# A change to a kernel

A Trainium2 kernel in Tile. Each change is traced through the code before it is run; then its result is given, and at the end why.

## The inputs

The reference program's inputs, by name, type and shape:

~~~text
x: float32 [8, 112, 256]
ctx_512: float32 [8, 375, 128]
L0_attn_Wih_q: float32 [1024, 256]
L0_attn_Whh_q: float32 [1024, 256]
L0_attn_b_q: float32 [1024]
L0_attn_Wih_k: float32 [1024, 256]
L0_attn_Whh_k: float32 [1024, 256]
L0_attn_b_k: float32 [1024]
L0_attn_Wq1: float32 [64, 256]
L0_attn_bq1: float32 [64]
L0_attn_Wq2: float32 [1024, 64]
L0_attn_bq2: float32 [1024]
L0_attn_Wk1: float32 [64, 256]
L0_attn_bk1: float32 [64]
L0_attn_Wk2: float32 [256, 64]
L0_attn_bk2: float32 [256]
L0_attn_Wv: float32 [256, 256]
L0_attn_bv: float32 [256]
L0_attn_Wo: float32 [256, 1024]
L0_xattn_Wq: float32 [256, 256]
L0_xattn_bq: float32 [256]
L0_xattn_Wk: float32 [128, 256]
L0_xattn_bk: float32 [256]
L0_xattn_Wv: float32 [128, 256]
L0_xattn_bv: float32 [256]
L0_ffn_w_gate: int32 [768, 256]
L0_ffn_w_up: int32 [768, 256]
L0_ffn_w_down: int32 [256, 768]
L1_attn_Wq: float32 [256, 256]
L1_attn_bq: float32 [256]
L1_attn_Wk: float32 [256, 256]
L1_attn_bk: float32 [256]
L1_attn_Wv: float32 [256, 256]
L1_attn_bv: float32 [256]
L1_attn_Wo: float32 [256, 256]
L1_attn_bo: float32 [256]
L1_xattn_Wq: float32 [256, 256]
L1_xattn_bq: float32 [256]
L1_xattn_Wk: float32 [128, 256]
L1_xattn_bk: float32 [256]
L1_xattn_Wv: float32 [128, 256]
L1_xattn_bv: float32 [256]
L1_xattn_Wo: float32 [256, 256]
L1_xattn_bo: float32 [256]
L1_ffn_gate_w: float32 [9, 256]
L1_ffn_dyn_gate_w: float32 [8, 128, 256]
L1_ffn_dyn_up_w: float32 [8, 128, 256]
L1_ffn_dyn_down_w: float32 [8, 256, 128]
L1_ffn_sh_gate_w: float32 [1, 512, 256]
L1_ffn_sh_up_w: float32 [1, 512, 256]
L1_ffn_sh_down_w: float32 [1, 256, 512]
L2_attn_Wq: float32 [256, 1024]
L2_attn_Wk: float32 [256, 512]
L2_attn_Wv: float32 [256, 512]
L2_attn_Wo: float32 [1024, 256]
L2_xattn_ln1_g: float32 [256]
L2_xattn_ln1_b: float32 [256]
L2_xattn_ln2_g: float32 [256]
L2_xattn_ln2_b: float32 [256]
L2_xattn_a1_wq: float32 [16, 256, 32]
L2_xattn_a1_wk: float32 [16, 256, 32]
L2_xattn_a1_wv: float32 [16, 256, 32]
L2_xattn_a1_li1_w: float32 [512, 256]
L2_xattn_a1_li1_b: float32 [256]
L2_xattn_a1_lnx_g: float32 [256]
L2_xattn_a1_lnx_b: float32 [256]
L2_xattn_a1_lny_g: float32 [256]
L2_xattn_a1_lny_b: float32 [256]
L2_xattn_a1_ln3_g: float32 [256]
L2_xattn_a1_ln3_b: float32 [256]
L2_xattn_a1_li2_w: float32 [256, 1024]
L2_xattn_a1_li2_b: float32 [1024]
L2_xattn_a1_li3_w: float32 [1024, 256]
L2_xattn_a1_li3_b: float32 [256]
L2_xattn_a2_wq: float32 [16, 256, 32]
L2_xattn_a2_wk: float32 [16, 128, 32]
L2_xattn_a2_wv: float32 [16, 128, 32]
L2_xattn_a2_li1_w: float32 [512, 256]
L2_xattn_a2_li1_b: float32 [256]
L2_xattn_a2_lnx_g: float32 [256]
L2_xattn_a2_lnx_b: float32 [256]
L2_xattn_a2_lny_g: float32 [128]
L2_xattn_a2_lny_b: float32 [128]
L2_xattn_a2_ln3_g: float32 [256]
L2_xattn_a2_ln3_b: float32 [256]
L2_xattn_a2_li2_w: float32 [256, 1024]
L2_xattn_a2_li2_b: float32 [1024]
L2_xattn_a2_li3_w: float32 [1024, 256]
L2_xattn_a2_li3_b: float32 [256]
L2_ffn_w1_w: float32 [1024, 256]
L2_ffn_w1_s: float32 [1024]
L2_ffn_w2_w: float32 [1024, 256]
L2_ffn_w2_s: float32 [1024]
L2_ffn_h1_w: float32 [1024, 1024]
L2_ffn_h1_s: float32 [1024]
L2_ffn_h2_w: float32 [1024, 1024]
L2_ffn_h2_s: float32 [1024]
L2_ffn_w3_w: float32 [256, 1024]
L2_ffn_w3_s: float32 [256]
L3_attn_Wp: float32 [256, 40]
L3_attn_bp: float32 [40]
L3_attn_Wv: float32 [256, 256]
L3_attn_Wo: float32 [256, 256]
L3_xattn_Wq: float32 [256, 256]
L3_xattn_Wkv: float32 [512, 128]
L3_xattn_Wo: float32 [256, 256]
L3_ffn_gate_w: float32 [1024, 256]
L3_ffn_up_w: float32 [1024, 256]
L3_ffn_down_w: float32 [256, 1024]
L3_ffn_s_in: float32 [1]
L3_ffn_s_in_down: float32 [1]
~~~

## The kernel

This version passes the check below. Parts that the changes do not touch are left out, as marked.

~~~python
from contextlib import ExitStack
import numpy as np
import concourse.bass as bass
import concourse.tile as tile
from concourse import bass_isa, mybir
from concourse._compat import with_exitstack
F32 = mybir.dt.float32
I32 = mybir.dt.int32
BF16 = mybir.dt.bfloat16
AF = mybir.ActivationFunctionType
ALU = mybir.AluOpType
AX = mybir.AxisListType
ET = mybir.EngineType
PSUM = bass.MemoryType.PSUM
P = 128
S, NB, D = 112, 8, 256
# ... lines 17 to 107 left out
        cols = slice(512 * j, 512 * j + 512)
# ... lines 109 to 182 left out
def _constants():
# ... lines 184 to 192 left out
    pick = np.zeros((P, 16, 32), f32)
    for r in range(16):
        pick[16 * np.arange(8) + r, r, np.arange(8)] = 1
    sums = (np.arange(P)[:, None] == 32 * np.arange(4)[None, :] + 16).astype(f32)
    return [
# ... lines 198 to 205 left out
        ("pick", pick.reshape(P, 512)),
# ... lines 207 to 209 left out
def _lay(parts, cols=None):
    at, where = 0, {}
# ... lines 212 to 240 left out
        self.tiles, self.dead = [], 0
# ... lines 242 to 253 left out
        i, at, rows, cols = self.where[name]
# ... lines 255 to 257 left out
class _Kernel:
# ... lines 259 to 264 left out
        ring = ctx.enter_context(tc.tile_pool(name="ring", bufs=NBUF))
# ... lines 266 to 280 left out
    def c(self, name):
        at, rows, cols = self.cw[name]
        return self.cst[:rows, at : at + cols]
    def v(self, name, i=0):
        at, rows, _ = self.vw[name]
        return self.vec[:rows, at + i : at + i + 1]
    def t(self, pool, shape, tag, dt=F32):
        self.n += 1
        return pool.tile(shape, dt, tag=tag, name=f"{tag}_{self.n}")
# ... lines 290 to 318 left out
    def normalise(self, src, dst, rows=S, n=NB):
        mv, rs = self.stats(src, rows, n)
        for i in range(n):
            self.nc.vector.tensor_scalar(
                dst[:rows, i, :], src[:rows, i, :], mv[:rows, i, 0:1], rs[:, i : i + 1],
                ALU.subtract, ALU.mult,
# ... lines 325 to 352 left out
    def softmax_rows(self, sc, work, heads, scale, mask=None):
# ... lines 354 to 361 left out
        nc.vector.tensor_tensor(e, src, mx[:, :, None].to_broadcast([S, heads, S]), ALU.subtract)
        nc.scalar.activation(e, e, AF.Exp, scale=scale)
        return e
    def heads_T(self, e, work, ps, heads, mask=None):
        nc = self.nc
        tp = self.t(ps, [P, 512], "tr")
        for j in range(heads):
            nc.tensor.transpose(tp[:S, j * S : (j + 1) * S], e[:, j, :], self.ident[:S, :S])
        eT = self.t(work, [P, 4, S], "eT")[:S, :heads, :]
        src = tp[:S, : heads * S].rearrange("p (h s) -> p h s", h=heads)
        if mask is None:
            self.cp(eT, src)
        else:
            nc.vector.tensor_tensor(eT, src, mask[:, None, :].to_broadcast([S, heads, S]), ALU.mult)
        return eT
    def scores(self, ps, qk):
        sc = self.t(ps, [P, 512], "sc")
        for j, (q, k) in enumerate(qk):
            self.mm(sc[:S, j * S : (j + 1) * S], [(q, k)])
        return sc[:S, : len(qk) * S].rearrange("p (h t) -> p h t", h=len(qk))
    def out_T(self, o, work, ps, cols):
        n = cols // P
        oT = self.t(work, [P, n, S], "oT")
        for c0 in range(0, n, 4):
            m = min(4, n - c0)
            tp = self.t(ps, [P, 512], "tr")
            for j in range(m):
                c = c0 + j
                self.nc.tensor.transpose(
                    tp[:, j * S : (j + 1) * S], o[:S, c * P : (c + 1) * P], self.ident[:S, :S]
                )
            self.cp(oT[:, c0 : c0 + m, :], tp[:, : m * S].rearrange("p (c s) -> p c s", c=m))
        return [oT[:, c, :] for c in range(n)]
    def project(self, ps, b, o_T, wo):
        out = self.t(ps, [P, 512], "mm")[:S, :D]
        self.mm(out, [(o, wo[:, c, :]) for c, o in enumerate(o_T)])
        return out
    def self_psum(self, ctx):
        return ctx.enter_context(self.tc.tile_pool(name="ps_self", bufs=2, space=PSUM))
    def l0_attn(self):
        nc, tc, w = self.nc, self.tc, self.w
        with ExitStack() as outer:
            keep = outer.enter_context(tc.tile_pool(name="l0a", bufs=1))
            hs = self.t(keep, [P, S, 2, 2, NB], "hs")
            vv = self.t(keep, [P, NB, 4, 65], "vv")
            with tc.tile_pool(name="ps_l0a", bufs=2, space=PSUM) as ps:
                xs = self.t(keep, [P, 2, S // 16, NB, 16], "xs")
                self.ln_T_mm(ps, xs)
                self.lstm(hs, xs, ps)
                w.done("l0a_b_k")
                wv = w("l0a_wv", 2)
                nc.gpsimd.memset(vv[:S, :, :, 64:65], 1.0)
                bv = w("l0a_bv").rearrange("p (h d) -> p h d", h=4)
                for b in range(NB):
                    pm = self.t(ps, [P, 512], "mm")[:S, :D]
                    self.mm(pm, [(x, wv[:, k, :]) for k, x in enumerate(self.tokens(b))])
                    nc.vector.tensor_tensor(
                        vv[:S, b, :, :64], pm.rearrange("p (h d) -> p h d", h=4), bv[:S], ALU.add
                    )
            self.l0_attend(hs, vv)
        w.done("l0a_bv")
    def ln_T_mm(self, ps, xs):
        self.normalise(self.x, self.xn)
        for half in range(2):
            for kc in range(2):
                tp = self.t(ps, [P, 512], "mm")
                for j in range(HB):
                    self.nc.tensor.transpose(
                        tp[:, j * S : (j + 1) * S],
                        self.xn[:S, half * HB + j, kc * P : (kc + 1) * P],
                        self.ident[:S, :S],
                    )
                bs = slice(half * HB, (half + 1) * HB)
                self.nc.vector.tensor_copy(
                    xs[:, kc, :, bs, :].rearrange("p m b r -> p b m r"),
                    tp[:, :HT].rearrange("p (b m r) -> p b m r", b=HB, r=16),
                )
                self.nc.scalar.copy(self.xnT[:, kc, half * HT : (half + 1) * HT], tp[:, :HT])
    def lstm(self, hs, xs, ps0):
        nc, tc = self.nc, self.tc
        G = range(4)
# ... lines 443 to 459 stand in the diff
                    nc.tensor.matmul(
                        g[32 * j : 32 * j + lhsT.shape[1], :], lhsT, rhs[:, at : at + 128],
                        start=start, stop=stop, skip_group_check=True,
                    )
# ... lines 464 to 470 stand in the diff
                    inputs(0, l, slice(512 * half, 512 * half + 512))
            later = [
                (m, l, slice(128 * q, 128 * q + 128))
                for m in range(1, S // 16) for l in range(2) for q in range(8)
            ]
            with tc.manual_schedule(engines={ET.PE, ET.DVE, ET.Activation}):
                gs = [from_inputs(0, 0), None]
                hT = [None, None]
                for t in range(S):
                    for l in range(2):
                        for part, g in enumerate(gs[l]):
                            for c in range(2):
                                if t > 0:
                                    product(g, hT[l][:, c, :NB], whh[l][:, c, :], l, part, False, c == 1)
                        ga, gb = gs[l]
                        if t + l < S:
                            gs[1 - l] = from_inputs(t + l, 1 - l)
                        sg = self.t(work, [P, 4, 64], f"sg{l}")
                        flat = sg.rearrange("p g u -> p (g u)")
                        nc.scalar.activation(flat[:, :64], ga[:, :64], AF.Tanh)
                        nc.scalar.activation(flat[:, 64:128], ga[:, 64:], AF.Sigmoid)
                        nc.scalar.activation(flat[:, 128:192], gb[:, :64], AF.Sigmoid)
                        nc.scalar.activation(flat[:, 192:], gb[:, 64:], AF.Sigmoid)
                        gg, ig, fg, og = (sg[:, i, :] for i in range(4))
                        if t == 0:
                            nc.vector.tensor_tensor(cell[l], ig, gg, ALU.mult)
                        else:
                            tmp = self.t(work, [P, 64], f"tmp{l}")
                            nc.vector.tensor_tensor(tmp, ig, gg, ALU.mult)
                            nc.vector.tensor_tensor(cell[l], cell[l], fg, ALU.mult)
                            nc.vector.tensor_tensor(cell[l], cell[l], tmp, ALU.add)
                        cT, oT = (self.t(work, [P, 2, 32], f"{n}T{l}") for n in "co")
                        nc.vector.transpose(cT.rearrange("p c b -> p (c b)"), cell[l])
                        nc.vector.transpose(oT.rearrange("p c b -> p (c b)"), og)
                        th = self.t(work, [P, 2, NB], f"th{l}")
                        nc.scalar.activation(th, cT[:, :, :NB], AF.Tanh)
                        hT[l] = self.t(work, [P, 2, NB], f"hT{l}")
                        nc.vector.tensor_tensor(hT[l], oT[:, :, :NB], th, ALU.mult)
                        nc.gpsimd.tensor_copy(hs[:, t, l, :, :], hT[l])
                        if later and (l == 0 or t % 8 == 0):
                            inputs(*later.pop(0))
    def l0_attend(self, hs, vv):
        nc, tc, w = self.nc, self.tc, self.w
        wo = w("l0a_wo", 8)
        with ExitStack() as ctx:
            acts = ctx.enter_context(tc.tile_pool(name="l0a_q", bufs=1))
            work = ctx.enter_context(tc.tile_pool(name="l0a_w", bufs=2))
            ps = self.self_psum(ctx)
            for half in range(2):
                bs = slice(half * HB, (half + 1) * HB)
                hid = []
                for l, name in ((0, "q"), (1, "k")):
                    pm = self.t(ps, [P, 512], "mm")[:64, :HT]
                    w1 = w(f"l0a_w{name}1", 2)
                    self.mm(
                        pm,
                        [(w1[:, k, :], hs[:, :, l, k, bs].rearrange("p t b -> p b t")) for k in range(2)],
                    )
                    h = self.t(acts, [64, HT], f"hid{name}")
                    nc.scalar.activation(h, pm, AF.Relu, bias=self.v(f"l0a_b{name}1"))
                    hid.append(h)
                qT = self.t(acts, [P, 8, HT], "qT")
                kT = self.t(acts, [P, 2, HT], "kT")
                for out, h, n, name, scale in ((qT, hid[0], 8, "q", 0.125), (kT, hid[1], 2, "k", 1.0)):
                    w2 = w(f"l0a_w{name}2")
                    for c in range(n):
                        pm = self.t(ps, [P, 512], "mm")[:, :HT]
                        self.mm(pm, [(w2[:, c * P : (c + 1) * P], h)])
                        nc.vector.tensor_scalar(
                            out[:, c, :], pm, self.v(f"l0a_b{name}2", c), scale, ALU.add, ALU.mult
                        )
                for j in range(HB):
                    b = half * HB + j
                    cols = slice(j * S, (j + 1) * S)
                    o = self.t(work, [P, 16, 64], "o")
                    for g in range(4):
                        r = slice((g % 2) * 64, (g % 2) * 64 + 64)
                        sc = self.scores(
                            ps, [(qT[r, (g // 2) * 4 + i, cols], kT[r, g // 2, cols]) for i in range(4)]
                        )
                        e = self.softmax_rows(sc, work, 4, 1.0, self.c("causal"))
                        eT = self.heads_T(e, work, ps, 4)
                        av = self.t(ps, [P, 512], "av")[:S, :260]
                        for i in range(4):
                            self.mm(av[:, i * 65 : (i + 1) * 65], [(eT[:, i, :], vv[:S, b, g, :])])
                        self.divided(o[:S, g * 4 : g * 4 + 4, :], av.rearrange("p (h d) -> p h d", h=4), 64)
                    oT = self.out_T(o.rearrange("p h d -> p (h d)"), work, ps, 1024)
                    self.add_to_x(b, self.project(ps, b, oT, wo))
    def divided(self, out, av, hd, factor=None):
        nc = self.nc
        n = out.shape[1]
        ri = self.t(self.small, [P, 16], "ri")[:S, :n]
        nc.vector.reciprocal(ri, av[:, :, hd])
        if factor is not None:
            nc.vector.tensor_scalar(ri, ri, factor, None, ALU.mult)
        nc.vector.tensor_tensor(
            out, av[:, :, :hd], ri[:, :, None].to_broadcast([S, n, hd]), ALU.mult
        )
    def l0_xattn(self):
        nc, tc, w = self.nc, self.tc, self.w
        with ExitStack() as ctx:
            acts = ctx.enter_context(tc.tile_pool(name="l0x", bufs=1))
            work = ctx.enter_context(tc.tile_pool(name="l0x_w", bufs=2))
            ps = ctx.enter_context(tc.tile_pool(name="ps_l0x", bufs=2, space=PSUM))
            self.ln_T(ps)
            wq, wk, wv = w("l0x_wq", 2), w("l0x_wk"), w("l0x_wv")
            bv = w("l0x_bv")
            qT = self.t(acts, [P, 2, T], "qT")
            for half in range(2):
                cols = slice(half * HT, (half + 1) * HT)
                for c in range(2):
                    pm = self.t(ps, [P, 512], "mm")[:, :HT]
                    self.mm(pm, [(wq[:, k, c * P : (c + 1) * P], self.xnT[:, k, cols]) for k in range(2)])
                    nc.vector.tensor_scalar(qT[:, c, cols], pm, self.v("l0x_bq", c), None, ALU.add)
            for b in range(NB):
                cT = self.ctxT[:, b * CTX : (b + 1) * CTX]
                kT = self.t(work, [P, 2, CTX], "kT")
                for c in range(2):
                    pm = self.t(ps, [P, 512], "mm")[:, :CTX]
                    self.mm(pm, [(wk[:, c * P : (c + 1) * P], cT)])
                    nc.scalar.activation(kT[:, c, :], pm, AF.Identity, bias=self.v("l0x_bk", c))
                vb = self.t(work, [P, NCH, D], "vb")
                for c in range(NCH):
# ... lines 594 to 601 left out
                nc.scalar.activation(e, sc, AF.Exp, bias=nm)
# ... lines 603 to 781 left out
    def cross(self, name, cT, qsrc, wq, wk, wv, wo, hd, scale, finish, ctx, bq=None, bk=None, bv=None):
        nc, tc = self.nc, self.tc
        acts = ctx.enter_context(tc.tile_pool(name=f"{name}_q", bufs=1))
        work = ctx.enter_context(tc.tile_pool(name=f"{name}_w", bufs=2))
# ... lines 786 to 793 left out
        def key(b, c):
# ... lines 795 to 800 left out
            else:
                nc.scalar.activation(keys[b][:, c, :], pm, AF.Identity, bias=self.v(bk, c))
# ... lines 803 to 827 left out
        def exponent(b, c):
            if c == 0:
                sums[b] = self.t(self.small, [P, 16], "xsu")[:S]
            for j, sc in enumerate(es[b, c]):
# ... lines 832 to 835 left out
                nc.scalar.activation(e, sc, AF.Exp, bias=nm, accum_out=sums[b][:, at : at + 1])
# ... lines 837 to 985 left out
    def route(self, ps, pool):
# ... lines 987 to 1005 left out
        tt(pr, dyn, bc(m), ALU.subtract)
# ... lines 1007 to 1024 left out
        for r in range(4):
# ... lines 1026 to 1032 left out
            tt(ex, left, bc(top), ALU.subtract)
# ... lines 1034 to 1038 left out
            tt(num, bc(top), dyn, ALU.subtract)
# ... lines 1040 to 1059 left out
        mk, before = t3("mk", 9), t3("before")
# ... lines 1061 to 1078 left out
        tt(ml, ml, bc(m, 9), ALU.subtract)
# ... lines 1080 to 1144 left out
    def affine_rows(self, t, g, bias):
        for b in range(NB):
            self.nc.gpsimd.tensor_tensor(t[:S, b, :], t[:S, b, :], g[:S, :], ALU.mult)
            self.nc.gpsimd.tensor_tensor(t[:S, b, :], t[:S, b, :], bias[:S, :], ALU.add)
# ... lines 1149 to 1177 left out
    def attended(self, xo, x1, bias, b, ps):
        nc = self.nc
        nc.gpsimd.tensor_tensor(xo[:S, b, :], x1[:S, b, :], bias[:S, :], ALU.add)
# ... lines 1181 to 1313 left out
    def mha_mlp(self, pf, xo):
        nc, tc, w = self.nc, self.tc, self.w
        li2, li3, b3 = w(f"{pf}_li2", 2), w(f"{pf}_li3", 8), w(f"{pf}_li3_b")
        with ExitStack() as ctx:
# ... lines 1318 to 1321 left out
            for half in range(2):
                toks = slice(half * HT, (half + 1) * HT)
                hT = self.t(acts, [P, 8, HT], "hT")
                for c in range(8):
                    pm = self.t(ps, [P, 512], "mm")[:, :HT]
                    self.mm(pm, [(li2[:, k, c * P : (c + 1) * P], self.xnT[:, k, toks]) for k in range(2)])
                    nc.scalar.activation(hT[:, c, :], pm, AF.Gelu, bias=self.v(f"{pf}_li2_b", c))
# ... lines 1329 to 1515 left out
    def quantise(self, pool, src, dst, rows, n, gs, amax=None):
# ... lines 1517 to 1536 left out
        nc.vector.tensor_tensor(sc, sc, st, ALU.subtract)
# ... lines 1538 to 1547 left out
        nc.vector.tensor_tensor(a, a, m, ALU.subtract)
# ... lines 1549 to 1678 left out
~~~

## The check

Each version is built for the chip and then run in the instruction-level simulator with its race detector on. The run must end, and the outputs must be finite and agree with the reference within bounds. A version can fail by a data race, a semaphore race, a deadlock, NaN or inf, wrong values, a read of memory that it has not written, or a refusal by the build. The simulator fills memory that was never written with NaN and refuses most reads of bytes that still belong to an earlier tile. Tile gives a tile its slot at its first write; tiles of one tag take their slots in the order in which the code first writes them, while other ready work may be reordered; a deadlock over slots is found when the kernel is built.

## Change 1, to the kernel above

~~~diff
--- before.py
+++ after.py
@@ -443,17 +443,26 @@
         whh = [self.w("l0a_hh_q", 2), self.w("l0a_hh_k", 2)]
         wih = [self.w("l0a_ih_q", 2), self.w("l0a_ih_k", 2)]
         bias = [self.w("l0a_b_q"), self.w("l0a_b_k")]
-        pick = self.c("pick").rearrange("p (r m) -> p r m", r=16)
         with tc.tile_pool(name="ps_lstm", bufs=1, space=PSUM) as ps, tc.tile_pool(
             name="lstm", bufs=2
         ) as work, tc.tile_pool(name="lstm_c", bufs=1) as cpool:
-            xw = self.t(cpool, [P, 2, S // 16, 1024], "xw")
+            xws = {}
+            pick = self.t(cpool, [P, 16, 32], "pick", BF16)
+            nc.vector.tensor_copy(pick, self.c("pick").rearrange("p (r m) -> p r m", r=16))
             cell = [self.t(cpool, [P, 64], f"cell{l}") for l in range(2)]
             def inputs(m, l, cols):
                 pm = self.t(ps0, [P, 512], "mm")[:, : cols.stop - cols.start]
                 steps = [xs[:, k, m, :, :].rearrange("p b r -> p (b r)") for k in range(2)]
                 self.mm(pm, [(x, wih[l][:, k, cols]) for k, x in enumerate(steps)])
-                nc.vector.tensor_tensor(xw[:, l, m, cols], pm, bias[l][:, cols], ALU.add)
+                if (m, l) not in xws:
+                    xws[m, l] = self.t(work, [P, 3, 1024], f"xw{l}", BF16)
+                hi, mid, lo = (xws[m, l][:, i, cols] for i in range(3))
+                x = self.t(work, [P, 512], "x")[:, : cols.stop - cols.start]
+                nc.vector.tensor_tensor(x, pm, bias[l][:, cols], ALU.add)
+                nc.gpsimd.tensor_copy(hi, x)
+                nc.gpsimd.tensor_tensor(x, x, hi, ALU.subtract)
+                nc.gpsimd.tensor_copy(mid, x)
+                nc.gpsimd.tensor_tensor(lo, x, mid, ALU.subtract)
             def product(g, lhsT, rhs, l, part, start, stop):
                 for j in G:
                     at = 256 * j + 128 * part
@@ -464,7 +473,9 @@
             def from_inputs(t, l):
                 gs = [self.t(ps, [P, 512], f"g{l}{part}")[:, :128] for part in range(2)]
                 for part, g in enumerate(gs):
-                    product(g, pick[:, t % 16, :], xw[:, l, t // 16, :], l, part, True, t == 0)
+                    for i in range(3):
+                        xw = xws[t // 16, l][:, i, :]
+                        product(g, pick[:, t % 16, :], xw, l, part, i == 0, t == 0 and i == 2)
                 return gs
             for l in range(2):
                 for half in range(2):
~~~

### Trace

1. The diff, hunk by hunk.
 - `xw`, one fp32 tile of `[P, 2, 7, 1024]` in `cpool` (bufs=1), goes. A dict `xws` replaces it.
 - `pick` becomes a BF16 tile `[P, 16, 32]` in `cpool`, written by a DVE `tensor_copy` from the constant.
 - `inputs` creates `xws[m, l]` in `work` (bufs=2), tag `xw{l}`, `[P, 3, 1024]` BF16. It also creates a staging tile `x`, tag `x`, `[P, 512]` fp32, bufs=2. DVE writes `x`; four Pool operations then produce `hi`, `mid` and `lo`.
 - `from_inputs` runs three products per part, with start at `i == 0` and stop at `t == 0 and i == 2`.

2. Space. The old `xw` took 2*7*1024*4 = 57344 bytes per partition. The new tiles take 2 tags * 2 slots * 6144 = 24576, plus 2*2048 for `x`, plus 1024 for `pick`, which is 29696. The footprint shrinks.

3. Are the new operands legal? Pool touches only `x` and `xws`, both in SBUF; the PSUM read of `pm` stays on DVE. The pick matmul has both operands BF16, and the recurrent matmul keeps its own operands; both write fp32 PSUM. The output `g[32*j : 32*j+32, :]` starts at partition 0, 32, 64 or 96. Nothing is refused here.

4. Do the values survive? `hi` rounds x, `x - hi` is left in fp32, `mid` rounds that, and `lo` holds the rest. Three BF16 pieces carry about 24 bits. `pick` holds 0 and 1, exact in BF16. For each quadrant j, start is set on the first matmul only, and the following ones add into the same columns of that quadrant. That matches the has_written rule in the Trainium skill, "PSUM — Partial Sum Buffer". The values hold.

5. Are the bytes written before they are read? The prologue calls `inputs(0, l, ...)` for both l and both halves, so all 1024 columns of `xws[0, l]` are written. Later chunks come 128 columns at a time, 8 per (m, l), 16 per m. Counting pops through the end of step t: one per t at l=0, plus one at each t divisible by 8, so N(t) = t + 2 + floor(t/8). N(13) = 15 + 1 = 16, so m=1 is complete before t=16. The key `xws[1, l]` exists when read. The Pool chain on `x` (read, in-place subtract, read, read) is a dependency that Tile tracks, cross-core or otherwise.

6. Question: can two slots per `xw{l}` hold what is live? `xws[m, 0]` is last read by `from_inputs(16m+15, 0)`, issued at t = 16m+14, l=1. The first write of `xws[m+2, 0]` is the Pool copy `hi`, created at pop number 16(m+1)+1. It has to wait for the release of `xws[m, 0]`.
 - m+2 = 2: N(13)=16, so the pop comes at t=14, l=0. The last read of `xws[0, 0]` is at t=14, l=1. PE reaches it without the Pool result, so it resolves.
 - m+2 = 3: N(27) = 29+3 = 32, so the pop comes at t=28, l=0. The last read of `xws[1, 0]` is at t=30, l=1.
 - m+2 = 4: N(41) = 43+5 = 48, so the pop comes at t=42, l=0. The last read of `xws[2, 0]` is `from_inputs(47, 0)` at t=46, l=1.
 The producer runs ahead by two more steps each round. The old `xw` held all seven m at once, so this lead cost nothing.

7. Does the t=28 wait stall anything needed? Call the staging tiles xa (t=28), xb (t=29), xc (t=30). Pool cannot drain xa until `xws[1, 0]` is released. xb takes the second slot of tag `x`. xc, written by DVE at t=30, l=0, needs xa's slot, so DVE stops there. PE at t=30, l=1 needs `hT[1]` of t=29, already made, and the `g0*` banks, freed by the activations of t=30, l=0. It then issues `from_inputs(31, 0)`. That releases `xws[1, 0]`, Pool drains xa and DVE resumes. `hT[0]` of t=30 needs the Pool copy of `hT[0]` of t=28, which precedes the waiting copy. This round closes.

8. The t=42 round by the same steps. xa at t=42, xb at t=43, xc at t=44, all at l=0; no t in 42..44 is divisible by 8. xa's first reader is `nc.gpsimd.tensor_copy(hi, x)` into `xws[4, 0]`, which waits for `xws[2, 0]`. xc's write `nc.vector.tensor_tensor(x, pm, bias...)` waits for xa's slot. The section is under `tc.manual_schedule(engines={ET.PE, ET.DVE, ET.Activation})`, which names DVE and PE as held in written order, so DVE stops at t=44, l=0, after making `hT[0]` of t=44. PE goes through t=44, l=1 with `hT[1]` of t=43, then t=45, l=0. At t=45, l=1 it needs `hT[1]` of t=44, made by DVE behind the stopped add. PE halts two half-steps before t=46, l=1.

9. Does the cycle depend on DVE's order alone? Suppose DVE could pass the stopped add. The `mm` PSUM tag has two slots. The `pm` of t=44 stays unread because its add has no `x` slot. The `pm` of t=45 takes the other slot and is unread too. The `pm` matmul at t=46, l=0 then needs a slot, and it stands on PE ahead of `from_inputs(47, 0)`. PE still halts. Reordering Pool work does not help either: every Pool reader of xa comes after, or is, the write of `xws[4, 0]`'s `hi`, since `x` is subtracted by `hi`.

10. Remaining places. `xws[4, 1]` would follow the same pattern but comes later. The `g` tags and `sg`, `hT` and `cell` are unchanged. No race appears: slot reuse is ordered by Tile's waits.

11. Weighing. The cycle is `xws[4, 0]` slot, held until PE at t=46; PE, held by DVE or by `mm`; DVE, held by the `x` slot; the `x` slot, held by Pool waiting for `xws[4, 0]`. It rests on counts in the printed lines and holds for either DVE order, and a slot deadlock is found when the kernel is built, ahead of any simulated value. The forecast is a deadlock. The one reservation is the exact meaning of the manual schedule, whose implementation is not printed.

Verdict before the run: it deadlocks (chance of passing: 6 in 100).

### Result

The version deadlocked.

~~~text
DeadlockException: Deadlock detected!
Tile w8_14499 (needed by I-14500, InstDMACopy from kernel.py::248) is waiting for a slot of tag 'w' of pool 'ring' (bufs=8); all of that tag's slots are held by w0_70, w1_72, w2_74, w3_76, w4_78, w5_80, w6_82, w7_84.
Tile xw0_810_5746 (needed by I-5749, InstTensorCopy from kernel.py::462) is waiting for a slot of tag 'xw0' of pool 'lstm' (bufs=2); all of that tag's slots are held by xw0_294_2094, xw0_552_3920.
Tile x_847_6005 (needed by I-6006, InstTensorTensor from kernel.py::461) is waiting for a slot of tag 'x' of pool 'lstm' (bufs=2); all of that tag's slots are held by x_811_5747, x_829_5876.
If the tiles on a line above must be live at the same time, raise bufs= for their tag or give some of them another tag.
  line 1686, in kernel: with tile.TileContext(nc) as tc:
~~~

## Trying a fix

Steps 6 to 9 found this: `xw0_810` is `xws[4, 0]`, its holders `xw0_294` and `xw0_552` are m=2 and m=3, and `x_847` waits behind `x_811` and `x_829`. A third `lstm` slot admits m=4 over released m=1, keeping the pop schedule.

~~~diff
--- before.py
+++ after.py
@@ -445,5 +445,5 @@
         bias = [self.w("l0a_b_q"), self.w("l0a_b_k")]
         with tc.tile_pool(name="ps_lstm", bufs=1, space=PSUM) as ps, tc.tile_pool(
-            name="lstm", bufs=2
+            name="lstm", bufs=3
         ) as work, tc.tile_pool(name="lstm_c", bufs=1) as cpool:
             xws = {}
~~~

With three slots, `xws[4, 0]`, `[5, 0]` and `[6, 0]` are first written at t=42, 56 and 71, after the last reads of m=1, 2 and 3 at t=30, 46 and 62; l=1 follows later. Space rises to 44032 bytes for `xw`, `x` and `pick`, plus about 3840 for small tiles, still below the old 57344. The `ring` wait should vanish as a consequence. Remaining risk: a fault in the mixed-dtype work that the deadlock hid. Chance of passing: 88 in 100.

The patched version passed the check.

The run confirms that a third slot ends the deadlock and that the BF16 split passes for values and races; the patched version was not run on a chip. The patch cures the fault for the check and keeps the early `inputs` calls. It gives up space: `bufs=3` also adds slots for `xw1`, `x` and the small tiles, 18176 bytes per partition in all. A pool for `xw0` alone would also hold the third slot; no run tested that.

## Why change 1 failed

A slot's next write waits for the last reader of the tile that held it, so that reader must not depend on the write or on anything held behind it. The rule comes from the message and the code. The old single `xw` held all seven m at once, so `inputs` could run ahead of `from_inputs` by any number of steps without waiting for a slot.

On a chip. The build stops while the instructions are being ordered, so no program exists and nothing reaches a chip.

The trace in hindsight. Step 8 decided it, on step 6's counts. The message has no line for PE, so its stop at t=45 is read from the code.

Step 10 is false where it says "`xws[4, 1]` would follow the same pattern". Its first call is the 57th, at t=49 (56 are done after t=48), while the last read of `xws[2, 1]`, `from_inputs(47, 1)`, is issued at t=47, l=0, so it has no lead.

The first result settles step 11's doubt about the manual schedule only in part: the cycle exists, but step 9's case of a reordered DVE was not run. The patched version fits the slot count of step 6, since m=4 then replaces m=1, last read at t=30.

To carry over. When a buffer that held all rounds becomes a few rotating slots, compare for each round the step of its first write with the step of the last read of the tile it replaces. If the write comes earlier, count how many steps the staging slots can absorb before an ordered engine stops.
